# A change to a kernel

A Trainium2 kernel in raw Bass. Each change is traced through the code before it is run; then its result is given, and at the end why.

## The inputs

From the reference program:

~~~python
kernel_name = 'mk_lm_tower_d1_tok_ids768_r4_5d402c'
~~~

The reference program's inputs, by name, type and shape:

~~~text
x: int32 [2, 1024]
mask_BS_f1_0: float32 [2, 1024]
L0_tok_W3: float32 [64, 5, 3]
L0_tok_W5: float32 [64, 5, 5]
L0_tok_W7: float32 [64, 5, 7]
L0_tok_ln_gamma: float32 [192]
L0_tok_ln_beta: float32 [192]
L0_attn_qkv_w: float32 [2304, 192]
L0_attn_qkv_b: float32 [2304]
L0_attn_proj_w: float32 [192, 768]
L0_attn_proj_b: float32 [192]
L0_ffn_gumbel_weights: float32 [3]
L0_ffn_n1l_g: float32 [192]
L0_ffn_n1l_b: float32 [192]
L0_ffn_n1s_g: float32 [192]
L0_ffn_n1s_b: float32 [192]
L0_ffn_w_qkv: float32 [192, 576]
L0_ffn_w_proj: float32 [192, 192]
L0_ffn_b_proj: float32 [192]
L0_ffn_n2l_g: float32 [192]
L0_ffn_n2l_b: float32 [192]
L0_ffn_n2s_g: float32 [192]
L0_ffn_n2s_b: float32 [192]
L0_ffn_w_fc1: float32 [192, 768]
L0_ffn_b_fc1: float32 [768]
L0_ffn_w_fc2: float32 [768, 192]
L0_ffn_b_fc2: float32 [192]
~~~

## The kernel

This version passes the check below. Parts that the changes do not touch are left out, as marked.

~~~python
from contextlib import ExitStack
import concourse.bass as bass
from concourse import mybir
F32 = mybir.dt.float32
F32R = mybir.dt.float32r
BF16 = mybir.dt.bfloat16
I32 = mybir.dt.int32
ALU = mybir.AluOpType
ACT = mybir.ActivationFunctionType
AX = mybir.AxisListType
P = 128
B = 2
S = 1024
N = B * S
C = 192
CH = C - P
TB = N // P
KB = S // P
HALF = S // 2
# ... lines 20 to 23 left out
MROW = 96
KC = MROW + 2
CONV_ROWS = 99
KEEP = [C, C // 2, C // 3]
HKEEP = [H, H // 2, H // 3]
F = 4 * C
FB = F // P
NROT = 3
NP = 4
def tower(nc, a, out):
    with ExitStack() as ctx:
        def sb(name, shape, dt=F32):
            return ctx.enter_context(nc.sbuf_tensor(name, shape, dt))
        def sem(name):
            return ctx.enter_context(nc.semaphore(name))
        PS = ctx.enter_context(nc.psum_tensor("PS", [P, 8, HALF], F32))
# ... lines 40 to 42 left out
        HT = sb("HT", [P, TB, C])
        XAh = sb("XAh", [P, N], F32R)
        XAl = sb("XAl", [P, N], F32R)
        XC = sb("XC", [P, N], F32R)
        BIG = sb("BIG", [P, 12288])
        QK = sb("QK", [P, 8 * S], F32R)
        PA = sb("PA", [P, 6 * S])
# ... lines 50 to 58 left out
        MZ = sb("MZ", [P, 2, KB, P], BF16)
# ... lines 60 to 63 left out
        identF = sb("identF", [P, P])
# ... lines 65 to 67 left out
        MV = sb("MV", [P, 5, TB, 2])
        SD = sb("SD", [P, 5, TB])
        RS = sb("RS", [P, 5, TB])
        NB = sb("NB", [P, 5, TB])
        gcols = sb("gcols", [P, 3, B, 2, 2])
# ... lines 73 to 76 left out
        maskc = sb("maskc", [P, TB])
        vocab = sb("vocab", [P, 1])
        gw = sb("gw", [P, 3])
        b1c = sb("b1c", [P, FB])
        rows = sb("rows", [P, 5, C])
        bias1 = sb("bias1", [P, C])
# ... lines 83 to 98 left out
        def psum_of(u):
            return PA[:, (NP + u % 2) * S:(NP + 1 + u % 2) * S]
        OT = BIG[:, :].rearrange("p (b h x n) -> p b h x n", b=B, h=PAIRS, x=2)
        Y = BIG[:, 0:TB * C].rearrange("p (t c) -> p t c", t=TB)
        NT = [BIG[:, o:o + TB * 2 * P].rearrange("p (t c) -> p t c", t=TB) for o in (TB * C, TB * C, 7168)]
# ... lines 104 to 106 left out
        HB = BIG[:, 3072:3072 + 3 * FB * HALF].rearrange("p (e m n) -> p e m n", e=3, m=FB)
        V2S = V1[:, 0, :, :].rearrange("p a b -> p (a b)")[:, 0:3 * KB * V2W].rearrange("p (u t d) -> p u t d", u=3, t=KB)
        O2U = [x[0:MROW, :].bitcast(F32).rearrange("p (g n) -> p g n", g=2) for x in (XAh, XAl)]
        R2 = [x.rearrange("p (b n) -> p b n", b=B) for x in (XC[0:MROW, :].bitcast(F32), BIG[0:MROW, 7168:9216])]
        O2 = BIG[0:MROW, 3072:3072 + 4 * S].rearrange("p (g b n) -> p g b n", g=2, b=B)
# ... lines 112 to 115 left out
        W2h = QK[:, 6 * S:6 * S + 6 * C]
        W2l = [QK[:, 6 * S + 6 * C:6 * S + 9 * C], WL[:, :, :, :].rearrange("p a b c -> p (a b c)")[:, 0:3 * C]]
# ... lines 118 to 123 stand in the diff
        def xbank(stage, g, c):
            return PS[:, (4 if stage else 0) + 2 * (g % 2) + c, :]
        QD = nc.dram_tensor("QD", [B, H, 2 * D2, S], F32, kind="Internal").ap()
        KD = nc.dram_tensor("KD", [B, H, 2 * D2, S], F32, kind="Internal").ap()
# ... lines 128 to 133 stand in the diff
        pool_step = sem("pool_step")
        consts = sem("consts")
        conv_in = sem("conv_in")
        conv_out = sem("conv_out")
# ... lines 138 to 145 stand in the diff
        std_ready = sem("std_ready")
# ... lines 147 to 152 stand in the diff
        wl_done = sem("wl_done")
        w_used = sem("w_used")
# ... lines 155 to 167 left out
        moved_b = [sem(f"moved_b{i}") for i in range(2)]
        moved_c = [sem(f"moved_c{i}") for i in range(2)]
# ... lines 170 to 175 stand in the diff
        q2_stored = [sem(f"q2_stored{i}") for i in range(2)]
        loaded3 = [sem(f"loaded{i}") for i in range(3)]
# ... lines 178 to 181 left out
        o2_stored = [sem(f"o2_stored{i}") for i in range(2)]
        o2_in = sem("o2_in")
# ... lines 184 to 189 stand in the diff
        nphase = {}
        def barrier(eng, name):
            nphase[name] = nphase.get(name, 0) + 1
            eng.drain().then_inc(phase_done, 1)
            eng.wait_ge(phase_done, 5 * nphase[name])
        block = ctx.enter_context(nc.Block())
        LN = [(HT, HT, 1e-12), (HT, NT[0], 1e-5), (HT, Y, 1e-5), (Y, NT[1], 1e-5), (Y, NT[2], 1e-5)]
# ... lines 197 to 205 stand in the diff
        def unit_tiles(j, var):
            t = []
# ... lines 208 to 223 left out
        BODY = sum(len(unit_tiles(j, MID)) for j in range(4))
        BODY0 = sum(len(unit_tiles(j, FIRST)) for j in range(4))
# ... lines 226 to 239 left out
        LOADS3 = 16 * 3
        AHEAD = 10
# ... lines 242 to 248 stand in the diff
                             (WP2[:, 0, :, :].rearrange("p b c -> p (b c)"), a["wp2"]),
                             (gw[:, :], a["gw"].partition_broadcast(P)),
                             (rows[:, :, :], a["rows"].partition_broadcast(P))]:
                sp.dma_start(dst, src).then_inc(loads, 16)
            sp.dma_start(WRAW[:, :, :, :].rearrange("p a b c -> p (a b c)"), a["w1"][0]).then_inc(raw1, 16)
            sp.dma_start(qkb[:, :], a["qkb"][0]).then_inc(raw1, 16)
            def move(k, nth):
                sp.wait_ge(ll_done, nth)
                mb, mc = moved_b[k % 2], moved_c[k % 2]
                for dst, src, sem_ in [(q_of(k)[0:D1], HH[0:D1], mb), (q_of(k)[D1:P], LL[0:D1], mb),
                                       (k_of(k)[0:D1], HH[D1:P], mb), (k_of(k)[D1:P], HH[D1:P], mb),
                                       (q2_of(k)[0:D1], HH[0:D1], mc), (k2_of(k)[0:D1], LL[D1:P], mc)]:
                    sp.dma_start(dst.bitcast(F32), src.bitcast(F32)).then_inc(sem_, 16)
# ... lines 262 to 276 left out
                    move(j, nth)
            body1(0, FIRST)
# ... lines 279 to 285 stand in the diff
                    .then_inc(loaded3[k % 3], 16)
                for part in range(2):
                    sp.dma_start(k3_of(k)[2 * D2 * part:2 * D2 * part + 2 * D2].bitcast(F32),
                                 KD[b, h, D2 * part:D2 * part + D2].unsqueeze(0).broadcast_to([2, D2, S]))\
                        .then_inc(loaded3[k % 3], 16)
            for n, (m, b) in enumerate(M2):
                sp.wait_ge(q2_high, 2 * n + 2)
                sp.wait_ge(q2_low, 2 * n + 2)
                dst = (QD if m < 2 else KD)[b, 6 * (m % 2):6 * (m % 2) + 6]
                sp.dma_start(dst[:, 0:D2, :], HS[n % 2][0:MROW].bitcast(F32)).then_inc(q2_stored[n % 2], 16)
                sp.dma_start(dst[:, D2:2 * D2, :], LS[n % 2][0:MROW].bitcast(F32)).then_inc(q2_stored[n % 2], 16)
# ... lines 297 to 319 left out
            def reciprocals_in(g):
                sp.wait_ge(sums_out, 64 * g + 64)
                for b in range(B):
                    sp.dma_start(R2[g][:, b, :], RD[g, b].unsqueeze(1).broadcast_to([H // 2, D2, S])).then_inc(r2_in, 16)
            def body2(it, last):
# ... lines 325 to 330 stand in the diff
                    gather(1, 0, 3)
                    sums(0)
# ... lines 333 to 346 left out
            body2(H // 3 - 1, True)
            for i in range(2):
# ... lines 349 to 359 stand in the diff
            sp.wait_ge(stored, 16 * TB)
            barrier(sp, "sp")
        @block.gpsimd
# ... lines 363 to 369 stand in the diff
            nc.gpsimd.tensor_copy(bias2[:, 0, :], rows[:, 3, :]).then_inc(pool_step, 1)
            nc.gpsimd.tensor_copy(biasM[:, 0, :], rows[:, 4, :]).then_inc(pool_step, 1)
            pool.wait_ge(pool_step, 5)
# ... lines 373 to 375 left out
            pool.wait_ge(consts, 6)
# ... lines 377 to 400 stand in the diff
            pool.sem_inc(psum_step, NP)
            def body1(p, var):
                for j in range(4):
                    u = 4 * p + j
                    for i in range(1, KB):
                        pool.wait_ge(rot_done, number(var, p, (j, "C", 1, i)) + 1)
                        if i == 1:
                            pool.wait_ge(rec_done, 4 * u + 4)
                            nc.gpsimd.tensor_tensor(psum_of(j), prob(0), prob(1), ALU.add).then_inc(psum_step, 1)
                        else:
                            pool.wait_ge(psum_step, NP + 7 * u + i - 1)
                            nc.gpsimd.tensor_tensor(psum_of(j), prob(i), psum_of(j), ALU.add).then_inc(psum_step, 1)
            body1(0, FIRST)
# ... lines 414 to 420 stand in the diff
                nc.gpsimd.memset(k3_of(i)[D1:P].bitcast(F32), 0.0).then_inc(consts, 1)
            pool.wait_ge(consts, 8 + 6)
# ... lines 423 to 430 stand in the diff
            pool.wait_ge(consts, 8 + 9 + 1)
            for b in range(B):
                nc.gpsimd.tensor_tensor(HT[:, KB * b:KB * b + KB, :], HT[:, KB * b:KB * b + KB, :],
                                        biasM[:, b, :].unsqueeze(1).broadcast_to([P, KB, C]), ALU.add).then_inc(ht_ready, 1)
# ... lines 435 to 442 left out
                        stage_v((j + 3) % 2, 3 * it + (j + 3) // 2, j)
# ... lines 444 to 462 stand in the diff
                                     scale=maskc[:, t:t + 1]).then_inc(h0_ready, 1)
            nx = [0]
            def x_parts(stage, g):
# ... lines 466 to 477 stand in the diff
                    act.wait_ge(var_ready, ITEM0[stage] + k + 1)
# ... lines 479 to 481 left out
                for k, (j, g) in enumerate(ITEMS[stage]):
                    if k + 1 < len(ITEMS[stage]):
# ... lines 484 to 492 stand in the diff
            act.sem_inc(o_copied, 1)
            def take(n):
                act.wait_ge(rot_ready, n + 1)
            def t_half(k, hh, hcol, n):
                take(n)
                nc.scalar.activation(TQ[:, HALF * hh:HALF * hh + HALF], rotT[k % NROT], ACT.Identity,
                                     scale=qks[:, 0:1], bias=qkbs[:, hcol:hcol + 1]).then_inc(rot_done, 1)
# ... lines 500 to 504 left out
            def m_tile(k, dst, hh, n):
                take(n)
                nc.scalar.activation(dst[MROW:MROW + 2, HALF * hh:HALF * hh + HALF], rotT[k % NROT][MROW:MROW + 2, :],
# ... lines 508 to 555 left out
            for n, (m, b) in enumerate(M2):
                for hh in range(2):
# ... lines 558 to 560 left out
                    nc.scalar.activation(HS[n % 2][0:MROW, HALF * hh:HALF * hh + HALF], PS[0:MROW, (2 * n + hh) % 4, :],
                                         ACT.Identity, scale=0.25 if m < 2 else 1.0).then_inc(q2_high, 1)
# ... lines 563 to 595 left out
            nh = 0
            for g in range(4):
                for e in range(1 if g < 2 else 3):
                    for m in range(FB):
                        act.wait_ge(fc1_ready, nh + 1)
                        if m == 0 and g > 0:
                            act.wait_ge(fc2_ready, 4 * g)
                        nc.scalar.activation(HB[:, e, m, :], PS[:, nh % 4, :], ACT.Gelu, bias=b1c[:, m:m + 1])\
                            .then_inc(fc1_used, 1)
                        nh += 1
            barrier(act, "act")
        @block.vector
        def _(dve):
            cnt = [0]
            def link(ins):
                cnt[0] += 1
                ins.then_inc(dve_step, 1)
                dve.wait_ge(dve_step, cnt[0])
            def note(ins):
                cnt[0] += 1
                ins.then_inc(dve_step, 1)
            nx = [0]
            def x_low(stage, g):
# ... lines 619 to 631 stand in the diff
                    src, _, eps = LN[j]
                    blocks = range(4 * g, 4 * g + 4)
                    for t in blocks:
                        note(nc.vector.bn_stats(STAT[:, j, t, :], src[:, t, :]))
                    dve.wait_ge(dve_step, cnt[0])
                    for t in blocks:
                        note(nc.vector.bn_aggr(MV[:, j, t, :], STAT[:, j, t, :]))
                    dve.wait_ge(dve_step, cnt[0])
                    nc.vector.tensor_scalar(SD[:, j, 4 * g:4 * g + 4], MV[:, j, 4 * g:4 * g + 4, 1], eps, None, ALU.add)\
                        .then_inc(var_ready, 1)
                stats(0)
                for k, (j, g) in enumerate(ITEMS[stage]):
                    if k + 1 < len(ITEMS[stage]):
                        stats(k + 1)
                    cols = slice(4 * g, 4 * g + 4)
                    dve.wait_ge(std_ready, ITEM0[stage] + k + 1)
# ... lines 648 to 656 stand in the diff
            link(nc.vector.tensor_tensor(WS[64:CONV_ROWS], PA[64:CONV_ROWS, N:N + C], WS[64:CONV_ROWS].bitcast(F32),
# ... lines 658 to 663 stand in the diff
                w = WP2[0:heads, 1, 0, 0:ch]
                note(nc.vector.scalar_tensor_tensor(out=w, in0=WP2[0:heads, 0, 0, 0:ch], scalar=gw[0:heads, i:i + 1], in1=w,
                                                    op0=ALU.mult, op1=ALU.add))
                for bias, r in ((bias2, 3), (biasM, 4)):
# ... lines 668 to 681 stand in the diff
                nc.vector.tensor_copy(WH[:, :, :, :], WRAW[:, :, :, :]).then_inc(wh_done, 1)
                dve.wait_ge(wh_done, 2 * p + 2)
                nc.vector.tensor_tensor(WL[:, :, :, :], WRAW[:, :, :, :], WH[:, :, :, :].bitcast(F32), ALU.subtract)\
                    .then_inc(wl_done, 1)
            def parts(u, n):
# ... lines 687 to 689 left out
                nc.vector.tensor_tensor(LL[:, :], TQ[:, :], HH[:, :].bitcast(F32), ALU.subtract).then_inc(ll_done, 1)
# ... lines 691 to 720 left out
            def outputs(u, jj, pp):
                dve.wait_ge(o_copied, u + 2)
                dve.wait_ge(rec_done, 8 + 4 * (u + 1))
                for lo in range(2):
                    half = lo if jj % 2 == 0 else 1 - lo
                    s = slice(D1 * lo, D1 * lo + D1)
                    dst = OT[s, jj // 2, pp, half, :] if isinstance(pp, int) else \
                        OT[s, jj // 2, bass.ds(pp, 1), half, :].rearrange("p a n -> p (a n)")
                    nc.vector.tensor_tensor(dst, ORAW[s, :], REC[s, :], ALU.mult).then_inc(ot_done, 1)
# ... lines 730 to 764 left out
            def before1(j, g):
                if j == 2:
                    for t in range(4 * g, 4 * g + 4):
                        dve.wait_ge(proj_ready, t + 2)
# ... lines 769 to 775 stand in the diff
                ins.then_inc(proj_used, 1)
            dve.wait_ge(ht_ready, 1)
            layer_norms(1, before1)
            dve.wait_ge(w_loaded, 16)
            link(nc.vector.tensor_copy(W2h, W2R))
            for i in range(2):
                s = slice(3 * C * i, 3 * C * i + 3 * C)
                nc.vector.tensor_tensor(W2l[i], W2R[:, s], W2h[:, s].bitcast(F32), ALU.subtract).then_inc(wl_done, 1)
            for n, (m, b) in enumerate(M2):
                for hh in range(2):
# ... lines 786 to 788 left out
                    s = slice(HALF * hh, HALF * hh + HALF)
                    nc.vector.scalar_tensor_tensor(out=LS[n % 2][0:MROW, s], in0=PS[0:MROW, (2 * n + hh) % 4, :],
                                                   scalar=0.25 if m < 2 else 1.0, in1=HS[n % 2][0:MROW, s].bitcast(F32),
                                                   op0=ALU.mult, op1=ALU.subtract).then_inc(q2_low, 1)
# ... lines 793 to 819 left out
            def scale_outputs(g):
                dve.wait_ge(o2_in, (64, 96)[g])
                dve.wait_ge(r2_in, 32 * (g + 1))
                for b in range(B):
                    nc.vector.tensor_tensor(O2[:, g, b, :], O2U[b][:, g, :], R2[g][:, b, :], ALU.mult).then_inc(ot_done, 1)
# ... lines 825 to 831 left out
            for b in range(B):
                note(nc.vector.tensor_tensor(Y[:, KB * b:KB * b + KB, :], Y[:, KB * b:KB * b + KB, :],
# ... lines 834 to 840 stand in the diff
            link(nc.vector.tensor_tensor(Ml, raw, Mh.bitcast(F32), ALU.subtract))
            scale_outputs(1)
            dve.wait_ge(dve_step, cnt[0])
            note(nc.vector.memset(Zh[64:MROW].bitcast(F32), 0.0))
            note(nc.vector.memset(Zl[64:MROW].bitcast(F32), 0.0))
            note(nc.vector.tensor_copy(Zh[0:64], Mh[0:64, 0:F].bitcast(F32)))
            note(nc.vector.tensor_copy(Zl[0:64], Ml[0:64, 0:F].bitcast(F32)))
            def before2(j, g):
                for t in range(4 * g, 4 * g + 4):
                    dve.wait_ge(proj_ready, TB + 1 + t + 1)
                    note_used(nc.vector.tensor_tensor(Y[:, t, :], PS[:, t % 4, 0:C], Y[:, t, :], ALU.add))
# ... lines 852 to 858 stand in the diff
        @block.tensor
        def _(pe):
            pe.wait_ge(conv_in, 1)
            pe.wait_ge(dve_step, 2)
            WS = HH[0:CONV_ROWS, 0:C]
            for t in range(TB):
                pe.matmul(PS[:, t // 2, 256 * (t % 2):256 * (t % 2) + C], QK[0:CONV_ROWS, P * t:P * t + P], WS,
                          start=True, stop=True).then_inc(conv_out, 1)
            pe.wait_ge(h0_ready, TB)
            for p in range(PAIRS):
                mm = pe.matmul(PS[:, 7, 0:C], bvc[:, p:p + 1].broadcast_to([P, P]), WP1[:, 0, p, :],
                               start=(p == 0), stop=(p == PAIRS - 1))
            mm.then_inc(proj_ready, 1)
            nx = [0]
            def transpose(stage, g):
                nx[0] += 1
                pe.wait_ge(twice_done, nx[0])
                if g >= 2:
                    pe.wait_ge(xt_high, 2 * (nx[0] - 2))
                for tb in range(4):
                    cols = slice(P * tb, P * tb + P)
                    pe.transpose(xbank(stage, g, 0)[:, cols], NT[stage][:, 4 * g + tb, 0:P], identF[:, :])
                    mm = pe.transpose(xbank(stage, g, 1)[:, cols], NT[stage][:, 4 * g + tb, P:2 * P], identF[:, :])
# ... lines 882 to 888 stand in the diff
            def a_tile(k, b, hd, hh):
                for c, (x, w, r) in enumerate(CHUNKS):
                    mm = pe.matmul(rotT[k % NROT], w[:, r, hd, :], x[:, S * b + HALF * hh:S * b + HALF * hh + HALF],
                                   start=(c == 0), stop=(c == len(CHUNKS) - 1))
                mm.then_inc(rot_ready, 1)
            def v_tile(k, b, part):
                for x_, t in enumerate(VBLK[part]):
                    for c, (x, w, r) in enumerate(CHUNKS):
                        mm = pe.matmul(rotT[k % NROT][:, P * x_:P * x_ + P], x[:, S * b + P * t:S * b + P * t + P],
                                       w[:, r, 2, :], start=(c == 0), stop=(c == len(CHUNKS) - 1))
                mm.then_inc(rot_ready, 1)
            def m_tile(k, j, hh):
                for i in range(4):
                    mm = pe.matmul(rotT[k % NROT][:, P * i:P * i + P], MZ[:, j % 2, 4 * hh + i, :], identB[:, :],
                                   start=True, stop=True)
                mm.then_inc(rot_ready, 1)
            def b_tile(q, k_, i, n):
                pe.wait_ge(rowmax, n - 1)
                for hh in range(2):
                    mm = pe.matmul(scoreB[i % 2][:, hh, :], q[:, P * i:P * i + P], k_[:, HALF * hh:HALF * hh + HALF],
                                   start=True, stop=True)
                mm.then_inc(b_ready, 1)
            pe.wait_ge(wl_done, 1)
            pe.wait_ge(bias_ready, 1)
# ... lines 913 to 920 left out
            for i in range(KB):
                if i < 2:
                    for hh in range(2):
                        mm = pe.matmul(scoreB[i % 2][:, hh, :], q_of(0)[:, P * i:P * i + P],
                                       k_of(0)[:, HALF * hh:HALF * hh + HALF], start=True, stop=True)
                    mm.then_inc(b_ready, 1)
# ... lines 927 to 934 left out
            def pv(j, i, u):
# ... lines 936 to 938 left out
                for lo in range(2):
                    half = lo if odd == 0 else 1 - lo
                    mm = pe.matmul(psO[D1 * lo:D1 * lo + D1, :], V1[:, b, i, D1 * odd:D1 * odd + D1],
                                   prob(i)[:, HALF * half:HALF * half + HALF], start=(i == 0), stop=(i == KB - 1))
                mm.then_inc(pv_done, 1)
            def den(k, j, u):
                pe.wait_ge(psum_step, NP + 7 * (u + 1))
                for lo in range(2):
                    half = lo if j % 2 == 0 else 1 - lo
                    mm = pe.matmul(rotT[k % NROT][D1 * lo:D1 * lo + D1, :], ones[:, :],
                                   psum_of(j)[:, HALF * half:HALF * half + HALF], start=True, stop=True)
                mm.then_inc(rot_ready, 1)
            def body1(p, var):
                for j in range(4):
# ... lines 953 to 955 left out
                    for i in range(KB):
# ... lines 957 to 962 left out
                        for tile in (t for t in unit_tiles(j, var) if t[0] == i):
                            _, kind, x, owner = tile
# ... lines 965 to 970 left out
                            if kind == "C":
# ... lines 972 to 975 left out
                                cols = slice(HALF * x, HALF * x + HALF)
# ... lines 977 to 1007 left out
            for t in range(TB):
# ... lines 1009 to 1013 left out
                for p in range(PAIRS):
                    mm = pe.matmul(PS[:, t % 4, 0:C], OT[:, b, p, half, P * blk:P * blk + P], WP1[:, half, p, :],
                                   start=(p == 0), stop=(p == PAIRS - 1))
                mm.then_inc(proj_ready, 1)
            pe.wait_ge(rot_done, R1)
# ... lines 1019 to 1025 stand in the diff
                m, b = M2[n // 2]
                if n >= 4:
                    pe.wait_ge(q2_low, n - 3)
                for c, (x, w, o) in enumerate(CH2):
                    mm = pe.matmul(PS[0:MROW, n % 4, :], w[:, o + MROW * m:o + MROW * m + MROW],
                                   x[:, S * b + HALF * (n % 2):S * b + HALF * (n % 2) + HALF], start=(c == 0), stop=(c == 4))
                mm.then_inc(q2_ready, 1)
            for t in range(TB):
                if t >= 4:
                    pe.wait_ge(q2_high, 16 + t - 3)
                for c, (x, w, o) in enumerate(CH2):
                    mm = pe.matmul(PS[:, 4 + t % 4, 0:C], x[:, P * t:P * t + P], w[:, o + 2 * C:o + 3 * C],
                                   start=(c == 0), stop=(c == 4))
                mm.then_inc(q2_ready, 1)
# ... lines 1040 to 1051 left out
            def pv2(j, i, u):
# ... lines 1053 to 1055 left out
                for g in range(4):
                    mm = pe.matmul(psO[32 * g:32 * g + V2W, 0:256], V2S[:, j % 3, i, :], prob(i)[:, 256 * g:256 * g + 256],
                                   start=(i == 0), stop=(i == KB - 1))
                mm.then_inc(pv_done, 1)
            def body2(it, last):
                base = R1 + it * 6 * ROT2
                for j in range(6):
                    u = 6 * it + j
                    k = ROT2 * j + PRO2
                    for i in range(KB):
# ... lines 1066 to 1077 left out
                        for hh in range(2):
                            pe.wait_ge(rot_done, base + k - NROT + 1)
                            mm = pe.matmul(rotT[k % NROT], k3_of(j)[0:KC, P * i:P * i + P],
                                           q3_of(j)[0:KC, HALF * hh:HALF * hh + HALF], start=True, stop=True)
                            mm.then_inc(rot_ready, 1)
# ... lines 1083 to 1100 left out
            def proj2(t, g):
                b, blk = t // KB, t % KB
                return pe.matmul(PS[:, t % 4, 0:C], O2[:, g, b, P * blk:P * blk + P], WP2[:, b, g, :],
# ... lines 1104 to 1107 left out
            for t in range(TB):
                if t >= 4:
                    pe.wait_ge(proj_used, TB + t - 3)
                    proj2(t, 0)
# ... lines 1112 to 1124 stand in the diff
                for e in evals:
                    chunks = (FULL, HALFW, THIRD)[e]
                    for m in range(FB):
                        if nh >= 4:
                            pe.wait_ge(fc1_used, nh - 3)
                        for c, (x, w, o) in enumerate(chunks):
                            mm = pe.matmul(PS[:, nh % 4, :], w[:, o + P * m:o + P * m + P], x[:, HALF * g:HALF * g + HALF],
                                           start=(c == 0), stop=(c == len(chunks) - 1))
# ... lines 1133 to 1149 stand in the diff
    import numpy as np
    import concourse.bacc as bacc
# ... lines 1152 to 1155 left out
    ids = np.full((B, S + 6), -1, np.int32)
    ids[:, 3:3 + S] = x["x"]
    win = np.full((CONV_ROWS, B, S), -1, np.int32)
    convw = np.zeros((CONV_ROWS, C), f32)
    vocab = np.full((P, 1), -2, f32)
    for at in (0, 64):
        for tap in range(7):
            for v in range(5):
                r = at + 5 * tap + v
                win[r] = ids[:, tap:tap + S]
                vocab[r] = v
# ... lines 1167 to 1179 left out
    for s_, n_ in ((1, "n1"), (2, "n2")):
# ... lines 1181 to 1216 left out
~~~

## The check

Each version is built for the chip and then run in the instruction-level simulator with its race detector on. The run must end, and the outputs must be finite and agree with the reference within bounds. A version can fail by a data race, a semaphore race, a deadlock, NaN or inf, wrong values, a read of memory that it has not written, or a refusal by the build. The simulator fills memory that was never written with NaN and refuses most reads of bytes that still belong to an earlier tile.

## Change 1, to the kernel above

~~~diff
--- before.py
+++ after.py
@@ -118,6 +118,8 @@
         HS = [HH[:, :], PA[:, 4 * S:5 * S].bitcast(F32R)]
         LS = [LL[:, :], PA[:, 5 * S:6 * S].bitcast(F32R)]
         M2 = [(m, b) for m in (0, 2, 1, 3) for b in range(B)]
+        WF1 = PA[:, 4 * S:4 * S + 2 * F]
+        WF2 = PA[:, 0:FB * C]
         def xs(stage, g, c):
             at = PA[:, 4 * S:6 * S] if stage == 0 else V1[:, :, :, :].rearrange("p b t d -> p (b t d)")
             return at[:, (2 * (g % 2) + c) * HALF:(2 * (g % 2) + c + 1) * HALF]
@@ -128,6 +130,7 @@
         OD = nc.dram_tensor("OD", [B, H, V2W, S], F32, kind="Internal").ap()
         RD = nc.dram_tensor("RD", [2, B, H // 2, S], F32, kind="Internal").ap()
         phase_done = sem("phase_done")
+        conv_loads = sem("conv_loads")
         loads = sem("loads")
         dve_step = sem("dve_step")
         act_step = sem("act_step")
@@ -138,8 +141,9 @@
         h0_ready = sem("h0_ready")
         bias_ready = sem("bias_ready")
         rs_ready = sem("rs_ready")
-        norm_done = sem("norm_done")
-        affine_done = sem("affine_done")
+        norm_act = sem("norm_act")
+        norm_dve = sem("norm_dve")
+        xc_low = sem("xc_low")
         twice_done = sem("twice_done")
         ht_ready = sem("ht_ready")
         var_ready = sem("var_ready")
@@ -147,6 +151,7 @@
         tr_done = sem("tr_done")
         xt_high = sem("xt_high")
         xt_t = sem("xt_t")
+        xt_t2 = sem("xt_t2")
         xt_low = sem("xt_low")
         raw1 = sem("raw1")
         wh_done = sem("wh_done")
@@ -170,6 +175,7 @@
         proj_ready = sem("proj_ready")
         proj_used = sem("proj_used")
         w_loaded = sem("w_loaded")
+        wfc2_loaded = sem("wfc2_loaded")
         q2_ready = sem("q2_ready")
         q2_high = sem("q2_high")
         q2_low = sem("q2_low")
@@ -184,6 +190,7 @@
         r2_in = sem("r2_in")
         fc1_ready = sem("fc1_ready")
         fc1_used = sem("fc1_used")
+        mixed = sem("mixed")
         fc2_ready = sem("fc2_ready")
         fc2_used = sem("fc2_used")
         stored = sem("stored")
@@ -197,9 +204,14 @@
         DOUBLE = [(0, 0), (0, 1), (1, 0), (0, 2), (1, 1), (0, 3), (1, 2), (1, 3)]
         ITEMS = [[(j, g) for j, g in DOUBLE], [(2 + j, g) for j, g in DOUBLE], [(4, g) for g in range(4)]]
         ITEM0 = [0, 8, 16]
+        ITEM0X = [0, 4, 8]
         TAKE = [{4: [0], 6: [1], 7: [2, 3]}, {4: [0], 6: [1], 7: [2, 3]}, {1: [0], 2: [1], 3: [2, 3]}]
-        def normed(stage, j, g):
-            return 4 * (ITEM0[stage] + ITEMS[stage].index((j, g)) + 1)
+        def wait_normed(eng, stage, j, g):
+            done = [i for st in ITEMS[:stage] for i in st] + ITEMS[stage][:ITEMS[stage].index((j, g)) + 1]
+            of_token = sum(i[0] == 0 for i in done)
+            eng.wait_ge(norm_dve, 4 * of_token + 2 * (len(done) - of_token))
+            if j > 0:
+                eng.wait_ge(norm_act, 2 * (len(done) - of_token))
         BSLOT = [0, 0, 1, 2, 2, 2, 1, 0]
         PRO = 9
         FIRST, MID, LAST = range(3)
@@ -242,7 +254,9 @@
         @block.sync
         def _(sp):
             for dst, src in [(PA[0:CONV_ROWS, 0:N].bitcast(I32), a["windows"]), (PA[0:CONV_ROWS, N:N + C], a["convw"]),
-                             (vocab[:, :], a["vocab"]), (maskc[:, :], a["mask"]), (identF[:, :], a["ident"]),
+                             (vocab[:, :], a["vocab"])]:
+                sp.dma_start(dst, src).then_inc(conv_loads, 16)
+            for dst, src in [(maskc[:, :], a["mask"]), (identF[:, :], a["ident"]),
                              (gcols[:, :, :, :, :].rearrange("p a b c d -> p (a b c d)"), a["gcols"]),
                              (qks[:, :], a["qks"]), (bvc[:, :], a["bvc"]), (b1c[:, :], a["b1c"]),
                              (WP1[:, :, :, :].rearrange("p a b c -> p (a b c)"), a["wp1"]),
@@ -279,7 +293,7 @@
             with sp.Fori(1, PAIRS - 1) as p:
                 body1(p, MID)
             body1(PAIRS - 1, LAST)
-            sp.wait_ge(norm_done, normed(1, 3, 3))
+            wait_normed(sp, 1, 3, 3)
             sp.dma_start(W2R, a["w2qkv"]).then_inc(w_loaded, 16)
             def load3(b, h, k):
                 sp.dma_start(q3_of(k)[0:4 * D2].bitcast(F32), QD[b, h].unsqueeze(0).broadcast_to([2, 2 * D2, S]))\
@@ -325,6 +339,7 @@
                 def reg(value):
                     return value if last else sp.snap(value)
                 if last:
+                    sp.dma_start(WF1, a["wfc1"]).then_inc(w_loaded, 16)
                     for i in range(2):
                         sp.wait_ge(o2_stored[i], 64 + 64 * 9)
                     gather(0, 0, 6)
@@ -349,11 +364,9 @@
                 sp.wait_ge(o2_stored[i], 64 * (H + 1))
             gather(1, 3, 6)
             sums(1)
-            sp.dma_start(PA[:, 4 * FB * C:4 * FB * C + 2 * F], a["wfc1"]).then_inc(w_loaded, 16)
-            sp.wait_ge(w_loaded, 32)
             reciprocals_out(1)
             reciprocals_in(1)
-            sp.dma_start(PA[:, 0:FB * C], a["wfc2"]).then_inc(w_loaded, 16)
+            sp.dma_start(WF2, a["wfc2"]).then_inc(wfc2_loaded, 16)
             for t in range(TB):
                 sp.wait_ge(fc2_used, t + 1)
                 sp.dma_start(out[P * t:P * t + P, :], HT[:, t, :]).then_inc(stored, 16)
@@ -363,7 +376,7 @@
         def _(pool):
             nc.gpsimd.memset(ones[:, :], 1.0).then_inc(consts, 1)
             nc.gpsimd.memset(MZ[:, :, :, :], 0.0).then_inc(consts, 1)
-            pool.wait_ge(loads, 16 * 13)
+            pool.wait_ge(loads, 16 * 10)
             nc.gpsimd.tensor_scalar(WP2[:, 1, :, :], WP2[:, 0, :, :], gw[0:MROW, 0:1], None, ALU.mult).then_inc(pool_step, 1)
             nc.gpsimd.tensor_scalar(bias2[:, 1, :], rows[:, 3, :], gw[:, 0:1], None, ALU.mult).then_inc(pool_step, 1)
             nc.gpsimd.tensor_scalar(biasM[:, 1, :], rows[:, 4, :], gw[:, 0:1], None, ALU.mult).then_inc(pool_step, 1)
@@ -377,24 +390,25 @@
             for i in range(2):
                 nc.gpsimd.memset(k2_of(i)[MROW:MROW + 2].bitcast(F32), 1.0).then_inc(consts, 1)
             pool.wait_ge(consts, 8)
-            naff = [0]
-            def affine(g):
-                pool.wait_ge(norm_done, normed(0, 0, g))
-                blocks = HT[:, 4 * g:4 * g + 4, :]
-                for r, op in ((0, ALU.mult), (1, ALU.add)):
-                    naff[0] += 1
-                    nc.gpsimd.tensor_tensor(blocks, blocks, rows[:, r, :].unsqueeze(1).broadcast_to([P, 4, C]), op)\
-                        .then_inc(affine_done, 1)
-                    pool.wait_ge(affine_done, naff[0])
             def twice(stage, j, g):
-                pool.wait_ge(norm_done, normed(stage, j, g))
+                wait_normed(pool, stage, j, g)
                 blocks = NT[stage][:, 4 * g:4 * g + 4, :]
                 nc.gpsimd.tensor_copy(blocks[:, :, C:2 * P], blocks[:, :, P:C]).then_inc(twice_done, 1)
-            for j, g in ITEMS[0]:
-                if j == 0:
-                    affine(g)
-                else:
-                    twice(0, 1, g)
+            def chunk_low(stage, g):
+                n = ITEM0X[stage] + g + 1
+                cols = slice(HALF * g, HALF * g + HALF)
+                pool.wait_ge(xt_high, 2 * n)
+                nc.gpsimd.tensor_tensor(XC[64:P, cols], xs(stage, g, 1)[64:P], XC[64:P, cols].bitcast(F32), ALU.subtract)\
+                    .then_inc(xc_low, 1)
+                pool.wait_ge(xc_low, n)
+            def x_work(stage, j):
+                for g in range(4):
+                    twice(stage, j, g)
+                    pool.wait_ge(twice_done, 4 * stage + g + 1)
+                    if g:
+                        chunk_low(stage, g - 1)
+                chunk_low(stage, 3)
+            x_work(0, 1)
             pool.wait_ge(bias_ready, 1)
             nc.gpsimd.tensor_tensor(HT[:, :, :], HT[:, :, :], bias1[:, :].unsqueeze(1).broadcast_to([P, TB, C]), ALU.add)\
                 .then_inc(ht_ready, 1)
@@ -414,7 +428,7 @@
             with pool.Fori(1, PAIRS - 1) as p:
                 body1(p, MID)
             body1(PAIRS - 1, LAST)
-            pool.wait_ge(norm_done, normed(1, 2, 0))
+            wait_normed(pool, 1, 2, 0)
             pool.wait_ge(psum_step, NP + 7 * 2 * H)
             for i in range(3):
                 nc.gpsimd.memset(q3_of(i)[D1:P].bitcast(F32), 0.0).then_inc(consts, 1)
@@ -423,8 +437,7 @@
             for i in range(3):
                 nc.gpsimd.memset(k3_of(i)[MROW:MROW + 2].bitcast(F32), 1.0).then_inc(consts, 1)
             pool.wait_ge(consts, 8 + 9)
-            for g in range(4):
-                twice(1, 3, g)
+            x_work(1, 3)
             pool.wait_ge(tr_done, 8)
             nc.gpsimd.memset(V2[:, :, :, :, D2:V2W], 1.0).then_inc(consts, 1)
             pool.wait_ge(q2_high, 16 + TB)
@@ -444,19 +457,13 @@
             with pool.Fori(0, H // 3 - 1) as it:
                 body2(it, False)
             body2(H // 3 - 1, True)
-            pool.wait_ge(w_loaded, 48)
-            w = PA[:, 0:FB * C]
-            for i in range(3):
-                nc.gpsimd.tensor_scalar(PA[:, (i + 1) * FB * C:(i + 2) * FB * C], w, gw[:, i:i + 1], None, ALU.mult)\
-                    .then_inc(pool_step, 1)
-            for g in range(4):
-                twice(2, 4, g)
+            x_work(2, 4)
             pool.wait_ge(ht_ready, 3)
             nc.gpsimd.tensor_tensor(HT[:, :, :], HT[:, :, :], Y[:, :, :], ALU.add).then_inc(ht_ready, 1)
             barrier(pool, "pool")
         @block.scalar
         def _(act):
-            act.wait_ge(loads, 16 * 13)
+            act.wait_ge(loads, 16 * 10)
             for t in range(TB):
                 act.wait_ge(conv_out, t // 2 * 2 + 2)
                 nc.scalar.activation(HT[:, t, :], PS[:, t // 2, 256 * (t % 2):256 * (t % 2) + C], ACT.Identity,
@@ -466,12 +473,13 @@
                 nx[0] += 1
                 act.wait_ge(tr_done, nx[0])
                 if g >= 2:
-                    act.wait_ge(xt_low, 2 * (nx[0] - 2))
+                    act.wait_ge(xt_low, nx[0] - 2)
                 cols = slice(HALF * g, HALF * g + HALF)
-                for c, dst in ((0, XAh), (1, XC)):
-                    for to, s_ in ((xs(stage, g, c), xt_t), (dst[:, cols], xt_high)):
-                        nc.scalar.activation(to, xbank(stage, g, c), ACT.Identity, scale=gcols[:, stage, g // 2, c, 0:1],
-                                             bias=gcols[:, stage, g // 2, c, 1:2]).then_inc(s_, 1)
+                for c, to, s_ in ((0, xs(stage, g, 0), xt_t), (0, XAh[:, cols], xt_high), (1, XC[:, cols], xt_high)):
+                    if c == 1:
+                        act.wait_ge(xt_t2, nx[0])
+                    nc.scalar.activation(to, xbank(stage, g, c), ACT.Identity, scale=gcols[:, stage, g // 2, c, 0:1],
+                                         bias=gcols[:, stage, g // 2, c, 1:2]).then_inc(s_, 1)
             def layer_norms(stage):
                 def deviation(k):
                     j, g = ITEMS[stage][k]
@@ -484,9 +492,9 @@
                         deviation(k + 1)
                     act.wait_ge(rs_ready, ITEM0[stage] + k + 1)
                     src, dst, _ = LN[j]
-                    for t in range(4 * g, 4 * g + 4):
+                    for t in range(4 * g, 4 * g + (0 if j == 0 else 2)):
                         nc.scalar.activation(dst[:, t, 0:C], src[:, t, :], ACT.Identity, scale=RS[:, j, t:t + 1],
-                                             bias=NB[:, j, t:t + 1]).then_inc(norm_done, 1)
+                                             bias=NB[:, j, t:t + 1]).then_inc(norm_act, 1)
                     for g_ in TAKE[stage].get(k, []):
                         x_parts(stage, g_)
             layer_norms(0)
@@ -619,13 +627,32 @@
                 nx[0] += 1
                 n = nx[0]
                 cols = slice(HALF * g, HALF * g + HALF)
+                dve.wait_ge(tr_done, n)
+                if g >= 2:
+                    dve.wait_ge(xc_low, n - 2)
+                nc.vector.tensor_scalar(xs(stage, g, 1), xbank(stage, g, 1), gcols[:, stage, g // 2, 1, 0:1],
+                                        gcols[:, stage, g // 2, 1, 1:2], ALU.mult, ALU.add).then_inc(xt_t2, 1)
                 dve.wait_ge(xt_high, 2 * n - 1)
                 nc.vector.tensor_tensor(XAl[:, cols], xs(stage, g, 0), XAh[:, cols].bitcast(F32), ALU.subtract)\
                     .then_inc(xt_low, 1)
-                dve.wait_ge(xt_high, 2 * n)
-                nc.vector.tensor_tensor(XC[64:P, cols], xs(stage, g, 1)[64:P], XC[64:P, cols].bitcast(F32), ALU.subtract)\
-                    .then_inc(xt_low, 1)
             def layer_norms(stage, before):
+                def normalise(j, g):
+                    src, dst, _ = LN[j]
+                    if j == 0:
+                        for step in range(2):
+                            for t in range(4 * g, 4 * g + 4):
+                                ins = nc.vector.scalar_tensor_tensor(
+                                    out=HT[:, t, :], in0=HT[:, t, :], scalar=(MV[:, j, t, 0:1], RS[:, j, t:t + 1])[step],
+                                    in1=rows[:, step, :], op0=(ALU.subtract, ALU.mult)[step], op1=(ALU.mult, ALU.add)[step])
+                                if step == 0:
+                                    note(ins)
+                                else:
+                                    ins.then_inc(norm_dve, 1)
+                            dve.wait_ge(dve_step, cnt[0])
+                    else:
+                        for t in range(4 * g + 2, 4 * g + 4):
+                            nc.vector.tensor_scalar(dst[:, t, 0:C], src[:, t, :], MV[:, j, t, 0:1], RS[:, j, t:t + 1],
+                                                    ALU.subtract, ALU.mult).then_inc(norm_dve, 1)
                 def stats(k):
                     j, g = ITEMS[stage][k]
                     before(j, g)
@@ -648,9 +675,10 @@
                     link(nc.vector.reciprocal(RS[:, j, cols], SD[:, j, cols]))
                     nc.vector.scalar_tensor_tensor(out=NB[:, j, cols], in0=MV[:, j, cols, 0], scalar=-1.0, in1=RS[:, j, cols],
                                                    op0=ALU.mult, op1=ALU.mult).then_inc(rs_ready, 1)
+                    normalise(j, g)
                     for g_ in TAKE[stage].get(k, []):
                         x_low(stage, g_)
-            dve.wait_ge(loads, 16 * 13)
+            dve.wait_ge(conv_loads, 16 * 3)
             E = QK[0:CONV_ROWS, 0:N]
             WS = HH[0:CONV_ROWS, 0:C]
             link(nc.vector.tensor_copy(WS, PA[0:CONV_ROWS, N:N + C]))
@@ -658,6 +686,7 @@
                                          ALU.subtract))
             nc.vector.tensor_scalar(E, PA[0:CONV_ROWS, 0:N].bitcast(I32), vocab[0:CONV_ROWS, 0:1], None, ALU.is_equal)\
                 .then_inc(conv_in, 1)
+            dve.wait_ge(loads, 16 * 10)
             link(nc.vector.tensor_copy(identB[:, :], identF[:, :]))
             dve.wait_ge(pool_step, 5)
             for i, heads, ch in ((1, HKEEP[1] * D2, KEEP[1]), (2, HKEEP[2] * D2, KEEP[2])):
@@ -668,14 +697,14 @@
                     note(nc.vector.scalar_tensor_tensor(out=bias[:, 1, 0:ch], in0=rows[:, r, 0:ch], scalar=gw[:, i:i + 1],
                                                         in1=bias[:, 1, 0:ch], op0=ALU.mult, op1=ALU.add))
                 dve.wait_ge(dve_step, cnt[0])
-            dve.wait_ge(proj_ready, 1)
-            nc.vector.tensor_tensor(bias1[:, :], PS[:, 7, 0:C], rows[:, 2, :], ALU.add).then_inc(bias_ready, 1)
             def before0(j, g):
                 if j == 0:
                     dve.wait_ge(h0_ready, 4 * g + 4)
                 else:
-                    dve.wait_ge(affine_done, 2 * g + 2)
+                    wait_normed(dve, 0, 0, g)
             layer_norms(0, before0)
+            dve.wait_ge(proj_ready, 1)
+            nc.vector.tensor_tensor(bias1[:, :], PS[:, 7, 0:C], rows[:, 2, :], ALU.add).then_inc(bias_ready, 1)
             def split_w(p):
                 dve.wait_ge(raw1, 32 * p + 32)
                 nc.vector.tensor_scalar(qkbs[:, :], qkb[:, :], qks[:, 0:1], None, ALU.mult).then_inc(wh_done, 1)
@@ -769,7 +798,7 @@
                         note_used(nc.vector.tensor_tensor(HT[:, t, :], PS[:, t % 4, 0:C], HT[:, t, :], ALU.add))
                     dve.wait_ge(proj_used, used[0])
                 else:
-                    dve.wait_ge(norm_done, normed(1, 2, g))
+                    wait_normed(dve, 1, 2, g)
             used = [0]
             def note_used(ins):
                 used[0] += 1
@@ -834,7 +863,7 @@
                                              bias2[:, b, :].unsqueeze(1).broadcast_to([P, KB, C]), ALU.add))
             sums_to_reciprocals(1)
             dve.wait_ge(w_loaded, 32)
-            raw = PA[:, 4 * FB * C:4 * FB * C + 2 * F]
+            raw = WF1
             Mh, Ml = QK[:, 0:2 * F], QK[:, 2 * F:4 * F]
             Zh, Zl = QK[0:MROW, 4 * F:5 * F], QK[0:MROW, 5 * F:6 * F]
             link(nc.vector.tensor_copy(Mh, raw))
@@ -852,7 +881,22 @@
                 dve.wait_ge(proj_used, used[0])
             layer_norms(2, before2)
             dve.wait_ge(ht_ready, 4)
+            nh = 0
             for t in range(TB):
+                g = t // 4
+                if t % 4 == 0:
+                    for e in range(3) if g >= 2 else ():
+                        for m in range(FB):
+                            h_ = HB[:, e, m, :]
+                            dve.wait_ge(fc1_used, FB * (2 + 3 * (g - 2) + e) + m + 1)
+                            if e == 0:
+                                ins = nc.vector.tensor_scalar(h_, h_, gw[:, 0:1], None, ALU.mult)
+                            else:
+                                dve.wait_ge(mixed, nh - FB + 1)
+                                ins = nc.vector.scalar_tensor_tensor(out=h_, in0=h_, scalar=gw[:, e:e + 1],
+                                                                     in1=HB[:, e - 1, m, :], op0=ALU.mult, op1=ALU.add)
+                            ins.then_inc(mixed, 1)
+                            nh += 1
                 dve.wait_ge(fc2_ready, t + 1)
                 nc.vector.tensor_tensor(HT[:, t, :], PS[:, 4 + t % 4, 0:C], HT[:, t, :], ALU.add).then_inc(fc2_used, 1)
             barrier(dve, "dve")
@@ -882,7 +926,8 @@
                 mm.then_inc(tr_done, 1)
             for g in range(4):
                 transpose(0, g)
-            pe.wait_ge(xt_low, 8)
+            pe.wait_ge(xt_low, 4)
+            pe.wait_ge(xc_low, 4)
             def free(n):
                 pe.wait_ge(rot_done, n - NROT + 1)
             CHUNKS = [(XAh, WH, 0), (XAl, WH, 0), (XAh, WL, 0), (XC, WH, 1), (XC, WL, 1)]
@@ -1019,7 +1064,8 @@
             pe.wait_ge(o_copied, 1 + 2 * H)
             for g in range(4):
                 transpose(1, g)
-            pe.wait_ge(xt_low, 16)
+            pe.wait_ge(xt_low, 8)
+            pe.wait_ge(xc_low, 8)
             CH2 = [(XAh, W2h, 0), (XAl, W2h, 0), (XAh, W2l[0], 0), (XC, W2h, 3 * C), (XC, W2l[1], 0)]
             pe.wait_ge(wl_done, PAIRS + 2)
             for n in range(16):
@@ -1112,13 +1158,14 @@
                 proj2(t, 1).then_inc(proj_ready, 1)
             for g in range(4):
                 transpose(2, g)
-            pe.wait_ge(xt_low, 24)
+            pe.wait_ge(xt_low, 12)
+            pe.wait_ge(xc_low, 12)
             Mh, Ml = QK[:, 0:2 * F], QK[:, 2 * F:4 * F]
             Zh, Zl = QK[0:MROW, 4 * F:5 * F], QK[0:MROW, 5 * F:6 * F]
             FULL = [(XAh, Mh, 0), (XAl, Mh, 0), (XAh, Ml, 0), (XC, Mh, F), (XC, Ml, F)]
             HALFW = [(XAh[0:MROW], Mh[0:MROW], 0), (XAl[0:MROW], Mh[0:MROW], 0), (XAh[0:MROW], Ml[0:MROW], 0)]
             THIRD = [(XAh[0:MROW], Zh, 0), (XAl[0:MROW], Zh, 0), (XAh[0:MROW], Zl, 0)]
-            pe.wait_ge(pool_step, 5 + 3)
+            pe.wait_ge(wfc2_loaded, 16)
             nh = 0
             for g in range(4):
                 evals = [0] if g < 2 else [0, 1, 2]
@@ -1133,17 +1180,17 @@
                         mm.then_inc(fc1_ready, 1)
                         nh += 1
                 pe.wait_ge(fc1_used, nh)
+                parts_ = [(0, 0, C)] if g < 2 else [(2, 0, KEEP[2]), (1, KEEP[2], KEEP[1]), (0, KEEP[1], C)]
+                if g >= 2:
+                    pe.wait_ge(mixed, 3 * FB * (g - 1))
                 for tb in range(4):
                     t = 4 * g + tb
                     if t >= 4:
                         pe.wait_ge(fc2_used, t - 3)
-                    for e in evals:
-                        ch = KEEP[e]
-                        w0 = 0 if g < 2 else (e + 1) * FB * C
+                    for e, c0, c1 in parts_:
                         for m in range(FB):
-                            mm = pe.matmul(PS[:, 4 + tb, 0:ch], HB[:, e, m, P * tb:P * tb + P],
-                                           PA[:, w0 + C * m:w0 + C * m + ch], start=(e == 0 and m == 0),
-                                           stop=(e == evals[-1] and m == FB - 1), skip_group_check=True)
+                            mm = pe.matmul(PS[:, 4 + tb, c0:c1], HB[:, e, m, P * tb:P * tb + P],
+                                           WF2[:, C * m + c0:C * m + c1], start=(m == 0), stop=(m == FB - 1))
                     mm.then_inc(fc2_ready, 1)
             barrier(pe, "pe")
 def kernel(**inputs):
~~~

### Trace

1. The diff in order.
 - Views: `WF1` = PA columns 4096:5632, `WF2` = PA columns 0:1152.
 - Semaphores: new `conv_loads`, `norm_act`, `norm_dve`, `xc_low`, `xt_t2`, `wfc2_loaded`, `mixed`; `norm_done` and `affine_done` go.
 - `wait_normed` replaces `normed`.
 - SP: three loads counted on `conv_loads`, ten on `loads`; wfc1 moves to the last `body2`; wfc2 gets its own semaphore.
 - Pool: `affine` goes, `chunk_low`/`x_work` come, the three scaled weight copies go.
 - ACT: half of the normalising, three ops per x chunk.
 - DVE: `xs(...,1)`, the other half of normalising, all of j=0, the bias1 add later, mixing of HB.
 - PE: new wait values, fc2 in column parts.

2. Load counts. The old list had 13 transfers: windows, convw, vocab, mask, ident, gcols, qks, bvc, b1c, wp1, wp2, gw, rows. Three plus ten remain. DVE waits `conv_loads` 48 before reading PA and vocab, and `loads` 160 before identF, gw and rows. ACT waits 160 before maskc. PE reads bvc and WP1 only after `h0_ready` 16, which ACT raises after its 160. Each wait equals its whole total, so no partial completion can satisfy it.

3. Counts of `wait_normed`. In stage 0 the order is (0,0),(0,1),(1,0),(0,2),(1,1),(0,3),(1,2),(1,3). DVE adds 4 per j=0 item and 2 otherwise; ACT adds 0 and 2. For (0,2): 3 token items and 1 other, 12+2 = 14, which is DVE's total after index 3. For (1,3): 16+8 = 24 and ACT 8. For (3,3): 16+24 = 40 and 24 = 2·12. For (4,0): 42 and 26. All match emission.

4. Can DVE wait on itself in `before0`? `stats(k+1)` precedes `normalise(k)`. `stats(2)` is (1,0) at k=1, needing (0,0), normalised at k=0. `stats(4)` needs index 1, `stats(6)` at k=5 needs index 3, `stats(7)` at k=6 needs index 5. Every need is earlier in the queue. In stage 1, `stats(2)` at k=1 also needs ACT's item 0, whose `rs_ready` was given at k=0.

5. Arithmetic of j=0: step 0 gives (x−mean)·rows0, step 1 multiplies by RS and adds rows1. This is the old normalise plus affine. Between steps `dve.wait_ge(dve_step, cnt[0])` covers the in-place read-after-write. RS comes through `link`. For the other j, (x−mean)·RS equals ACT's x·RS+NB.

6. Does a write to Y or NT land on OT still being read? OT for b=0 is BIG 0:6144. DVE writes Y (0:3072) for (2,0) only after `stats(1)`, whose `before1` waited `proj_ready` through t=7, the last b=0 block. (3,1) follows `stats(5)`, which covers t=15. Order holds for both writers, ACT being behind `rs_ready`.

7. X chunks, a possible cycle. Stage 0, k=4: Pool has done `twice` for g=0, PE gives `tr_done` 1; DVE writes xs and raises `xt_t2` 1, then waits `xt_high` 1, which ACT raises before its own wait on `xt_t2` 1. ACT reaches `xt_high` 2, Pool runs `chunk_low(0)`. g=1 at k=6 needs `twice` g=1, which waits for index 4 only, already past on both engines. At k=7, g=2 needs `twice_done` 3, behind `chunk_low(0)`, already satisfiable, and index 6. g=3 needs `twice_done` 4 behind `chunk_low(1)`, needing `xt_high` 4 from k=6. Stage 2 with TAKE {1,2,3} runs the same way. No cycle.

8. Reuse of xs and banks. xs(…,1) at g=2: DVE waits `xc_low` n−2, the Pool reader. xs(…,0): ACT waits `xt_low` nx−2, the DVE reader. PE rewrites banks 0/1 at g=2 after `xt_high` 2(nx−2); the second of those follows ACT's wait for `xt_t2`, so DVE's read is closed too. DVE and ACT read bank c=1 in sequence by that same wait; ACT's c=0 reads are another bank, as the Trainium skill's PSUM page requires of two engines. GpSimd's `chunk_low` touches SBUF only.

9. PE waits: 4/8/12 on both `xt_low` and `xc_low`, one increment per chunk over three stages. XC rows 0:64 are covered since `xc_low` follows `xt_high` 2n.

10. bias1 is read later from bank 7. Stage 0 transposes use banks 0–3, and PE holds at `bias_ready` 1 before tiles. Pool's HT add waits for `bias_ready` after its `x_work(0,1)`, which needed both (1,3) halves. Neither chain loops back.

11. FC mixing. e=0: h0·g0; e=1: h1·g1+HB0; e=2: h2·g2+HB1. Parts (2,0:64),(1,64:96),(0,96:192) reproduce the three gated sums for KEEP 192, 96, 64. First trip t=8: `fc1_used` 13 upward, `mixed` waits 1 at e=1 and 7 at e=2. At t=12, `fc1_used` starts from 31 and ends at 48, the total; `mixed` ends at 36, and PE waits 18 then 36.

12. Is HB overwritten early? ACT's g=3 gelu waits `fc2_ready` 12, which PE raises after `mixed` 18 and its reads. DVE at t=8 needs g=2 gelus, which need `fc2_ready` 8, free of DVE's t=8 work. No loop.

13. Three start flags in one bank: each column part finishes all six m before the next start. The PSUM page says a start clears bits over the bank and leaves data, so finished parts survive. The removed `skip_group_check` is thus not needed by open groups.

14. wfc2: PA 0:1152 held prob tiles; the DMA stays behind the final `o2_stored` waits, and PE waits `wfc2_loaded` 16. The removed scaled copies leave `pool_step` at 5, matching DVE's wait.

15. wfc1 now lands in PA 4096:5632 during the last `body2`. Printed users of that range are stage-0 xs, `psum_of` and HS[1]/LS[1]. The first two end before stage 1 finishes. HS[1]/LS[1] are stored to QD/KD and then reloaded before stage-2 scores. The lines holding SP's waits on `q2_stored` and the places of the stage-2 output and sum buffers are left out; no printed line puts a live buffer there. `w_loaded` 32 still needs both transfers, and DVE passed 16 long before the second was issued.

16. Weighing: no printed line gives a fault. The riskiest new access is the early write of WF1 over the HS[1]/LS[1] range; its reading side is closed by `dve.wait_ge(w_loaded, 32)`, its writing side rests on omitted waits. Next is DVE's read of bank c=1, closed by `act.wait_ge(xt_t2, nx[0])`. The forecast is a pass.

Verdict before the run: it passes the check (chance of passing: 79 in 100).

### Result

The version passed the check.

## Why change 1 passed

A near version failed with a semaphore race:

~~~text
SemaphoreRace: DVE (I-3770) increments semaphore 112:norm_done from 12 to 13 and is not ordered after Pool (I-629)'s wait for it >= 12, which can be met by Activation (I-1289) (incremented it to 11), Activation (I-1290) (incremented it to 12) and also by Activation (I-1289) (incremented it to 11) and this update: on hardware the wait may pass after either.
~~~

From that version to this one (the hunks that bear on the fault; 7 others are left out):

~~~diff
--- before.py
+++ after.py
@@ -142,5 +142,6 @@
         bias_ready = sem("bias_ready")
         rs_ready = sem("rs_ready")
-        norm_done = sem("norm_done")
+        norm_act = sem("norm_act")
+        norm_dve = sem("norm_dve")
         xc_low = sem("xc_low")
         twice_done = sem("twice_done")
@@ -205,6 +207,10 @@
         ITEM0X = [0, 4, 8]
         TAKE = [{4: [0], 6: [1], 7: [2, 3]}, {4: [0], 6: [1], 7: [2, 3]}, {1: [0], 2: [1], 3: [2, 3]}]
-        def normed(stage, j, g):
-            return 4 * (ITEM0[stage] + ITEMS[stage].index((j, g)) + 1)
+        def wait_normed(eng, stage, j, g):
+            done = [i for st in ITEMS[:stage] for i in st] + ITEMS[stage][:ITEMS[stage].index((j, g)) + 1]
+            of_token = sum(i[0] == 0 for i in done)
+            eng.wait_ge(norm_dve, 4 * of_token + 2 * (len(done) - of_token))
+            if j > 0:
+                eng.wait_ge(norm_act, 2 * (len(done) - of_token))
         BSLOT = [0, 0, 1, 2, 2, 2, 1, 0]
         PRO = 9
@@ -386,5 +392,5 @@
             pool.wait_ge(consts, 8)
             def twice(stage, j, g):
-                pool.wait_ge(norm_done, normed(stage, j, g))
+                wait_normed(pool, stage, j, g)
                 blocks = NT[stage][:, 4 * g:4 * g + 4, :]
                 nc.gpsimd.tensor_copy(blocks[:, :, C:2 * P], blocks[:, :, P:C]).then_inc(twice_done, 1)
@@ -489,5 +495,5 @@
                     for t in range(4 * g, 4 * g + (0 if j == 0 else 2)):
                         nc.scalar.activation(dst[:, t, 0:C], src[:, t, :], ACT.Identity, scale=RS[:, j, t:t + 1],
-                                             bias=NB[:, j, t:t + 1]).then_inc(norm_done, 1)
+                                             bias=NB[:, j, t:t + 1]).then_inc(norm_act, 1)
                     for g_ in TAKE[stage].get(k, []):
                         x_parts(stage, g_)
@@ -642,10 +648,10 @@
                                     note(ins)
                                 else:
-                                    ins.then_inc(norm_done, 1)
+                                    ins.then_inc(norm_dve, 1)
                             dve.wait_ge(dve_step, cnt[0])
                     else:
                         for t in range(4 * g + 2, 4 * g + 4):
                             nc.vector.tensor_scalar(dst[:, t, 0:C], src[:, t, :], MV[:, j, t, 0:1], RS[:, j, t:t + 1],
-                                                    ALU.subtract, ALU.mult).then_inc(norm_done, 1)
+                                                    ALU.subtract, ALU.mult).then_inc(norm_dve, 1)
                 def stats(k):
                     j, g = ITEMS[stage][k]
~~~

The easiest place to break is Pool's `twice(0, 1, 0)`, which copies columns of four blocks. DVE fills two and ACT two, and no wait keeps DVE from running ahead to the next item.

The near version counted both engines on `norm_done` and waited for `4 * (ITEM0[stage] + ITEMS[stage].index((j, g)) + 1)`, 12 for item (1,0). DVE gives 4 + 4 for the two token items and 2 for this one; ACT gives the last 2. `deviation(k + 1)` stands before ACT's normalising, so DVE can reach item (0,2) while ACT still works on (1,0). Then ACT brings the count to 11, DVE's next increment makes it 12, and Pool passes with one ACT block unwritten. The message names this: >= 12 met by I-1289 and I-1290, or by I-1289 and DVE I-3770.

Now ACT increments only `norm_act` and DVE only `norm_dve`. For (1,0), `wait_normed` asks 10 of DVE and 2 of ACT, so neither engine's later work can stand in for the other's. The deciding rule fits the message: an increment that a `wait_ge` did not count, but that can stand in for one that it counted, must be ordered after that wait or after the increments that it counted, and DVE's I-3770 was ordered after neither. That the early copy takes unfinished data follows from the code; it was not run on a chip.

The trace in hindsight. The forecast was right. Step 3 decided the point nearest the fault: it counted DVE and ACT apart and found "All match emission"; recounting gives 14 for (0,2), 24 and 8 for (1,3), 40 and 24 for (3,3), 42 and 26 for (4,0). It never said why one shared count would fail, and the last step called the WF1 write the riskiest instead. Steps 14 and 15 leaned on left-out lines: that PA 0:1152 "held prob tiles" is a guess from `NP`, and the `q2_stored` waits are not printed. The pass settles for the simulator that no unordered access to WF1 or WF2 was reported, and that the `xt_t2` and `xc_low` chains end.

To carry over. When one engine's work is split between two that may run ahead of each other, check whether a wait on a shared count can be met by the faster engine's next item; a separate semaphore for each incrementing engine, each with its own total, closes that.
